# Reordering of the hand-off from the attention layer to the aggregation layer, with a fifth accumulation bank and a separate finish for the last row block

A Trainium2 kernel in raw Bass, reviewed for correctness before it was run.

## The reference

~~~python
import numpy as np
import jax
import jax.numpy as jnp
def _softmax(x, axis=-1):
    return jax.nn.softmax(x, axis=axis)
def _gelu(x):
    return jax.nn.gelu(x, approximate=True)
def _silu(x):
    return jax.nn.silu(x)
def _sigmoid(x):
    return jax.nn.sigmoid(x)
def _layernorm(x, axis=-1, eps=1e-05):
    m = jnp.mean(x, axis=axis, keepdims=True)
    v = jnp.var(x, axis=axis, keepdims=True)
    return (x - m) / jnp.sqrt(v + eps)
def _scatter_add(tgt, idx, src, axis=0):
    return tgt.at[idx].add(src)
def _segment_sum(src, seg, n):
    return jax.ops.segment_sum(src, seg, n)
kernel_name = 'mk_adj_preln_d2_adj_r2_1d5219'
def setup_inputs(seed: int=0):
    np.random.seed(seed)
    _w = jnp.asarray
    def _rec_inputs():
        import jax
        import jax.numpy as jnp
        _gk = jax.random.key(seed)
        x = -0.0002928 + 1 * jax.random.normal(jax.random.fold_in(_gk, 1), (2048, 256), jnp.float32)
        _a = jax.random.bernoulli(jax.random.fold_in(_gk, 2), 0.0078125, (2048, 2048))
        _a = jnp.logical_or(_a, jnp.swapaxes(_a, -1, -2))
        _a = jnp.logical_or(_a, jnp.eye(2048, dtype=bool))
        _af = _a.astype(jnp.float32)
        _af = _af * jax.random.uniform(jax.random.fold_in(_gk, 3), (2048, 2048), jnp.float32, 0.05, 1000000000.0)
        adj = _af
        return (x, adj)
    x, adj = _rec_inputs()
    def _L0_gnn_setup():
        import jax, jax.numpy as jnp
        import numpy as np
        N_HEADS = 4
        N_HIDDEN = 256
        SLOPE = 0.01
        NEG = -1000000000.0
        key = jax.random.key(seed)
        k1, k2, k3, k4 = jax.random.split(key, 4)
        N, F_IN = (4096, 256)
        h = jax.random.normal(k1, (N, F_IN), dtype=jnp.float32)
        W = jax.random.normal(k2, (F_IN, N_HIDDEN * N_HEADS), dtype=jnp.float32) * 0.05
        a = jax.random.normal(k3, (N_HEADS, 2 * N_HIDDEN, 1), dtype=jnp.float32) * 0.05
        adj_mat = jnp.where(jax.random.uniform(k4, (N, N)) < 0.01, 0.0, NEG).astype(jnp.float32)
        return {'h': h, 'adj_mat': adj_mat, 'W': W, 'a': a}
    _L0_gnn_all = _L0_gnn_setup()
    _L0_gnn_in = {k: v for k, v in _L0_gnn_all.items() if k in ('W', 'a')}
    del _L0_gnn_all
    def _L1_gnn_setup():
        import jax, jax.numpy as jnp
        import numpy as np
        N = 4096
        F_IN = 256
        F_OUT = 256
        DENSITY = 0.01
        key = jax.random.key(seed)
        k_x, k_adj, k_w, k_b = jax.random.split(key, 4)
        input_features = jax.random.normal(k_x, (N, F_IN), dtype=jnp.float32)
        adj = (jax.random.uniform(k_adj, (N, N)) < DENSITY).astype(jnp.float32)
        idx = jnp.arange(N)
        adj = adj.at[idx, idx].set(1.0)
        W = jax.random.normal(k_w, (F_IN, F_OUT), dtype=jnp.float32) / np.sqrt(F_IN)
        b = jax.random.normal(k_b, (F_OUT,), dtype=jnp.float32) * 0.01
        return {'input_features': input_features, 'adj': adj, 'W': W, 'b': b}
    _L1_gnn_all = _L1_gnn_setup()
    _L1_gnn_in = {k: v for k, v in _L1_gnn_all.items() if k in ('W', 'b')}
    del _L1_gnn_all
    return {'x': x, 'adj': adj, 'L0_gnn_W': _L0_gnn_in['W'], 'L0_gnn_a': _L0_gnn_in['a'], 'L1_gnn_W': _L1_gnn_in['W'], 'L1_gnn_b': _L1_gnn_in['b']}
def reference(x, adj, L0_gnn_W, L0_gnn_a, L1_gnn_W, L1_gnn_b):
    import jax
    import jax.numpy as jnp
    def _L0_gnn_ref(h, adj_mat, W, a):
        import jax, jax.numpy as jnp
        import numpy as np
        N_HEADS = 4
        N_HIDDEN = 256
        SLOPE = 0.01
        NEG = -1000000000.0
        N = h.shape[0]
        ht = (h @ W).reshape(N, N_HEADS, N_HIDDEN).transpose(1, 0, 2)
        a_src = a[:, :N_HIDDEN, 0]
        a_dst = a[:, N_HIDDEN:, 0]
        src = jnp.einsum('hnd,hd->hn', ht, a_src)
        dst = jnp.einsum('hnd,hd->hn', ht, a_dst)
        e = jax.nn.leaky_relu(src[:, :, None] + dst[:, None, :], SLOPE) + adj_mat[None]
        att = jax.nn.softmax(e, axis=-1)
        h_prime = jnp.einsum('hij,hjd->hid', att, ht)
        return h_prime.mean(axis=0)
    def _L1_gnn_ref(input_features, adj, W, b):
        import jax, jax.numpy as jnp
        import numpy as np
        N = 4096
        F_IN = 256
        F_OUT = 256
        DENSITY = 0.01
        A = (adj != 0).astype(input_features.dtype)
        hidden = input_features @ W + b
        deg = jnp.sum(A, axis=0)
        return A @ hidden / deg[:, None]
    h = jnp.maximum(_layernorm(x, axis=-1), 0.0)
    x = x + _L0_gnn_ref(h, adj, L0_gnn_W, L0_gnn_a)
    h = jnp.maximum(_layernorm(x, axis=-1), 0.0)
    x = x + _L1_gnn_ref(h, adj, L1_gnn_W, L1_gnn_b)
    return x
_drawn_inputs = setup_inputs
def setup_inputs(seed=0):
    import zlib
    import numpy as np
    out = dict(_drawn_inputs(seed))
    spreads = {}
    factors = {'L1_gnn_b': 6.897}
    for name, (base, spread) in spreads.items():
        noise = np.random.default_rng([zlib.crc32(name.encode()), seed]).standard_normal(out[name].shape)
        drawn = base * np.exp(spread * noise) if base else spread * noise
        out[name] = jnp.asarray(drawn.astype(out[name].dtype))
    for name, factor in factors.items():
        out[name] = (out[name] * factor).astype(out[name].dtype)
    return out
~~~

## The kernel before

This version passed the check below.

Parts that the change does not touch are left out, as marked.

~~~python
from contextlib import ExitStack
import concourse.bass as bass
from concourse import mybir
P = 128
N = 2048
F = 256
HEADS = 4
NB = N // P
FK = F // P
UNITS = NB * HEADS
CH = NB // 2
BUFS = 4
BANK = 512
SLOPE = 0.01
EPS = 1e-5
P_SCALE = 2.0 ** 15
H_SCALE = 2.0 ** 11
W_SCALE = 2.0 ** 15
HT_SCALE = 2.0 ** -19
OUT_SCALE = 1.0 / (HEADS * P_SCALE * H_SCALE * W_SCALE * HT_SCALE)
def gnn_kernel(nc, x, adj, w0, a0, w1, b1, out):
    fp32 = mybir.dt.float32
# ... lines 23 to 27 left out
    ALU = mybir.AluOpType
    ACT = mybir.ActivationFunctionType
    AX0 = mybir.AxisListType
    x1_dram = nc.dram_tensor("x1_scratch", (N, F), fp32, kind="Internal").ap()
    hid_dram = nc.dram_tensor("hidden_scratch", (N, F), fp32, kind="Internal").ap()
    dst_dram = nc.dram_tensor("dst_scratch", (HEADS, N), fp32, kind="Internal").ap()
# ... lines 34 to 38 left out
    with ctx:
# ... lines 40 to 53 left out
        D = place("dst_rows", [P, HEADS, N], fp32)
        AT = place("mask_t", [P, NB, CH, P, 2], u8)
        H = place("h_w_split", [P, HEADS, NB, 2 * F], fp16)
        E = place("logits", [P, HEADS - 1, N], fp32)
        ADJ = place("adj_rows", [P, 2, N], fp32)
        PA = place("probs_hi", [P, 2, N], fp16)
        PB = place("probs_lo", [P, 2, N], fp16)
        TA = place("probs_hi_t", [P, 2, NB, P], fp16)
        TB = place("probs_lo_t", [P, 2, NB, P], fp16)
# ... lines 63 to 66 left out
        DP = place("dst_pieces", [P, BANK], bf16)
        ident = place("ident", [P, P], fp32)
        src = place("src_bias", [P, UNITS], fp32)
        SEL = place("pick_rows", [P, HEADS], bf16)
# ... lines 71 to 83 left out
        MRL = alias("mask_rows_last", [P, N], u8, "logits", 2 * N)
        MTF = alias("mask_t_first", [P, 2, CH, P, 2], u8, "logits")
        ONES = place("ones", [P, 2], bf16)
# ... lines 87 to 89 left out
        HID = alias("hidden", [P, F], fp32, "x1_norm")
        XA = alias("x_all", [P, NB, F], fp32, "logits")
        WR = alias("w0_raw", [P, FK, HEADS * F], fp32, "dst_rows", 4 * 2 * N)
        WT = alias("w0_t", [P, HEADS, FK, FK, P], fp32, "dst_rows", 4 * 3 * N)
        WAX = alias("wa_spread", [P, FK, 4, P], fp32, "dst_rows", 4 * N)
        HT = alias("h_t", [P, FK, N], fp32, "probs_hi")
        SD = alias("src_dst_rows", [P, BANK], fp32, "probs_hi_t")
        DS = alias("dst_split", [P, BANK], fp32, "adj_rows", 4 * N)
        WS = alias("w0_split", [P, 2, FK, HEADS * F], fp16, "mask_t", 4 * N)
        HS = alias("h_split", [P, 2, FK, N], fp16, "mask_t", 8 * N)
        o = 0
        AX = alias("a_columns", [P, 4, HEADS, FK], fp32, "x1_norm", o)
        o += 4 * 4 * HEADS * FK
        AR = alias("a_rows", [2 * HEADS * FK, P], fp32, "x1_norm", o)
        o += 4 * P
        MV = alias("x_mean_var", [P, NB, 2], fp32, "x1_norm", o)
        o += 4 * NB * 2
        VE = alias("x_var_eps", [P, NB], fp32, "x1_norm", o)
        o += 4 * NB
        RS = alias("x_rstd", [P, NB], fp32, "x1_norm", o)
        o += 4 * NB
        MB = alias("x_bias", [P, NB], fp32, "x1_norm", o)
        o += 4 * NB
        WM = alias("w_max", [P, 8], fp32, "x1_norm", o)
        o += 4 * 8
        ST = alias("x_stats", [P, NB, 6], fp32, "x1")
        HN1L = alias("x1_norm_last", [P, F], fp32, "logits", 8 * N)
        HT1L = alias("h1_t_last", [P, FK, P], fp32, "logits", 8 * N + 4 * F)
        HIDL = alias("hidden_last", [P, F], fp32, "logits", 8 * N + 8 * F)
        DGC = alias("deg_counts", [P, N], bf16, "logits", 8 * N + 16 * F)
        MCX = alias("mask_columns_next", [P, 1, NB, P], f32r, "logits", 4 * N)
# ... lines 121 to 126 left out
        def row_buffers(b):
            return (HN1L, HT1L, HIDL) if isinstance(b, int) and b == NB - 1 else (HN1, HT1, HID)
        def mask_of(q, j):
            return MCX[:, q - BUFS, :, :] if isinstance(q, int) and q == BUFS else MC[:, j, :, :]
        HIN = alias("hidden_in", [P, CH, 2, F], fp32, "adj_rows")
        HO = alias("hidden_split", [P, NB, 2 * F], f32r, "dst_rows")
        X1R = alias("x1_in", [P, CH, 2, F], fp32, "h_w_split")
        MC = alias("mask_columns", [P, BUFS, NB, P], f32r, "probs_hi")
        OH = alias("out_half", [P, BUFS, F], fp32, "h_w_split", 4 * NB * F)
        OX = alias("out_half_x1", [P, BUFS, F], fp32, "h_w_split", 4 * NB * F + 4 * BUFS * F)
        OUT = alias("out_rows", [P, 2, F], fp32, "h_w_split", 4 * NB * F + 8 * BUFS * F)
        rdeg = alias("rdeg", [P, NB], fp32, "h_w_split", 4 * NB * F + 10 * BUFS * F + 4 * NB)
        def psum(name, cols):
            return ctx.enter_context(nc.psum_tensor(name, [P, cols], fp32))
        R = psum("ps_relu", N)
        Q = psum("ps_q", N)
        PW = [Q[:, BANK * j:BANK * (j + 1)] for j in range(4)]
        ACC, PHB, PGB = PW[0:2], PW[2], PW[3]
        PH, PG = PHB[:, 0:F], PGB[:, 0:F]
        DGP = ACC[0][:, 0:NB]
        PP = [Q[:, 0:2 * BANK], Q[:, 2 * BANK:4 * BANK]]
        AXP = PGB[:, 0:2 * HEADS * FK].rearrange("p (h s c) -> p h s c", h=HEADS, s=2)
        MAXT, MAXB = R[0:1, 0:P], R[:, BANK:BANK + 2]
        WAP = R[:, 2 * BANK:2 * BANK + FK * 4 * HEADS].rearrange("p (k q h) -> p k q h", k=FK, q=4)
        DSP, SRT = R[:, 2 * BANK:3 * BANK], R[:, 3 * BANK:4 * BANK]
        AC = [R[:, BANK * j:BANK * (j + 1)] for j in range(BUFS)]
        def sem(name):
            return ctx.enter_context(nc.semaphore(name))
        x_in = [sem(f"x_in{g}") for g in range(4)]
        w0_in, a0_in, w1_in, b1_in = sem("w0_in"), sem("a0_in"), sem("w1_in"), sem("b1_in")
        adj_in, xres_in = [sem("adj_in0"), sem("adj_in1")], sem("xres_in")
        x1_stored, hid_stored = sem("x1_stored"), sem("hid_stored")
        hid_in = [sem(f"hid_in{n}") for n in range(4)]
        x1_in, out_stored = [sem(f"x1_in{n}") for n in range(3)], [sem("out_stored0"), sem("out_stored1")]
        dst_stored, dst_in = sem("dst_stored"), [sem(f"dst_in{h}") for h in range(HEADS)]
        zeroed, ident_ready, power_ready = sem("zeroed"), sem("ident_ready"), sem("power_ready")
        vec_step = sem("vec_step")
        x_veps_ready = sem("x_veps_ready")
        x_var_ready, x_rstd_ready, x_bias_ready = sem("x_var_ready"), sem("x_rstd_ready"), sem("x_bias_ready")
# ... lines 166 to 201 left out
        PARTS = [(0, 3), (3, 6), (6, 7), (7, 8)]
        GROUPS = 2 * NB
        def has(u):
            return not isinstance(u, int) or 0 <= u < UNITS
        def past(u, least):
            return not isinstance(u, int) or u >= least
        def block_loop(eng, body, first=4, last=2):
# ... lines 209 to 213 left out
            for ib in range(NB - last, NB):
                body(ib, ib % 2)
        def final(ib):
            return isinstance(ib, int) and ib == NB - 1
        def logits_of(h, parity):
# ... lines 219 to 221 left out
        def _(sp):
# ... lines 223 to 235 left out
            def store_hidden(b):
                sp.wait_ge(hid_ready, b + 1)
                passed(b)
                sp.dma_start(hid_dram[bass.ds(b * P, P), :], row_buffers(b)[2][:, :]).then_inc(hid_stored, 16)
            def store_x1(b):
                sp.wait_ge(x1_ready, b + 1)
                passed(b)
                sp.dma_start(x1_dram[bass.ds(b * P, P), :], X1[:, :]).then_inc(x1_stored, 16)
            def load_residual(b):
                if past(b, 1):
                    sp.wait_ge(norm1_ready, b)
                    passed(b)
                    sp.wait_ge(x1_stored, 16 * b)
                    passed(b)
                sp.dma_start(X1[:, :], x[bass.ds(b * P, P), :]).then_inc(xres_in, 16)
            def load_adj(ib, parity):
                if isinstance(ib, int) and ib == 1:
                    sp.wait_ge(pieces_ready, 1)
                else:
                    sp.wait_ge(probs_lo_ready, 4 * ib - 4)
                    passed(ib)
                sp.dma_start(ADJ[:, parity, :], adj[bass.ds(ib * P, P), :]).then_inc(adj_in[parity], 16)
            def transpose_hi(u, e):
                sp.wait_ge(probs_hi_ready, u + 1)
# ... lines 260 to 264 left out
            def transpose_lo(u, e):
                sp.wait_ge(probs_lo_ready, u + 1)
                passed(u)
                if past(u, 2):
                    sp.wait_ge(unit_multiplied, u - 1)
                    passed(u)
                sp.dma_start_transpose(TB[:, e, :, :], PB[:, e, :]).then_inc(lo_in[e], 16)
            def transpose_mask(b):
                sp.wait_ge(mask_rows_ready, b + 1)
                if b < 2:
                    sp.wait_ge(probs_lo_ready, UNITS - 3)
                else:
                    sp.wait_ge(mask_in[b % 2], 16 * (b // 2))
                rows = mask_t(b // 2, b % 2).rearrange("p b c i t -> p (b c i t)")
                sp.dma_start_transpose(rows.bitcast(u16).rearrange("p (c i) -> p c i", c=CH),
                                       mask_rows_of(b).bitcast(u16)).then_inc(mask_in[b % 2], 16)
            def load_hidden(n):
                lo, hi = PARTS[n]
                sp.wait_ge(hid_stored, 32 * hi)
                sp.dma_start(HIN[:, lo:hi, :, :], paired(hid_dram)[:, lo:hi, :, :]).then_inc(hid_in[n], 16)
            def slot(ib, h, parity):
                u = 4 * ib + h
                if has(u + 2):
                    transpose_hi(u + 2, h % 2)
                if h == 1 and past(ib, 2):
                    store_hidden(ib - 2)
                if h == 1 and past(ib, 1):
                    store_x1(ib - 1)
                if h == 3 and not final(ib):
                    load_residual(ib)
                if has(u + 2):
                    transpose_lo(u + 2, h % 2)
                if h == 1 and not (isinstance(ib, int) and ib + 2 >= NB):
                    load_adj(ib + 2, parity)
                if isinstance(ib, int) and ib == NB - 2 and h == 3:
                    transpose_mask(0)
                    transpose_mask(1)
                if isinstance(ib, int) and ib == NB - 2 and h == 1:
                    sp.wait_ge(probs_lo_ready, UNITS - 4)
                    load_hidden(0)
                if final(ib) and h == 1:
                    load_residual(ib)
                    transpose_mask(2)
                    transpose_mask(3)
                    sp.wait_ge(probs_lo_ready, UNITS)
                    load_hidden(1)
            sp.wait_ge(sd_ready, 1)
            for c in range(4):
                sp.dma_start(dst_dram[:, BANK * c:BANK * (c + 1)], SD[32 * c:32 * c + HEADS, :])\
                    .then_inc(dst_stored, 16)
            sp.wait_ge(dst_stored, 64)
            def load_dst(h):
                sp.dma_start(D[:, h, :], dst_dram[h, :].partition_broadcast(P)).then_inc(dst_in[h], 16)
            load_dst(1)
            sp.wait_ge(w_lo_ready, 2)
            load_dst(2)
            load_dst(3)
            load_dst(0)
            load_adj(1, 1)
            transpose_hi(0, 0)
            transpose_lo(0, 0)
            transpose_hi(1, 1)
            transpose_lo(1, 1)
            def body(ib, parity):
                for h in range(HEADS):
                    slot(ib, h, parity)
            block_loop(sp, body)
            load_hidden(2)
            sp.wait_ge(unit_multiplied, UNITS - 3)
            sp.wait_ge(x1_stored, 16 * (NB - 2))
            sp.dma_start(X1R[:, 0:2, :, :], paired(x1_dram)[:, 0:2, :, :]).then_inc(x1_in[0], 16)
            transpose_mask(4)
            store_hidden(NB - 2)
            store_x1(NB - 1)
            transpose_mask(5)
            transpose_mask(6)
            store_hidden(NB - 1)
            load_hidden(3)
            sp.dma_start(X1R[:, 2:CH - 1, :, :], paired(x1_dram)[:, 2:CH - 1, :, :]).then_inc(x1_in[1], 16)
            sp.wait_ge(x1_stored, 16 * NB)
            sp.dma_start(X1R[:, CH - 1:CH, :, :], paired(x1_dram)[:, CH - 1:CH, :, :]).then_inc(x1_in[2], 16)
            def store(c, t):
                sp.wait_ge(out_ready, 2 * c + t + 1)
                if not isinstance(c, int):
                    passed(c)
                rows = paired(out)[:, bass.ds(c, 1), t, :].rearrange("p b f -> p (b f)")
                sp.dma_start(rows, OUT[:, t, :]).then_inc(out_stored[t], 16)
            for b in range(7, 10):
                transpose_mask(b)
            for q in range(4):
                store(q // 2, q % 2)
                if q < 3:
                    transpose_mask(10 + 2 * q)
                    transpose_mask(11 + 2 * q)
            with sp.Fori(2, CH) as c:
                for t in range(2):
                    store(c, t)
            for t in range(2):
                sp.wait_ge(out_stored[t], 16 * CH)
        @block.gpsimd
        def _(pool):
            nc.gpsimd.memset(ident[:, :], 0.0).then_inc(zeroed, 1)
            nc.gpsimd.memset(power[:, :], -0.5).then_inc(power_ready, 1)
            pool.wait_ge(zeroed, 1)
            nc.gpsimd.affine_select(out=ident[:, :], in_=ident[:, :], compare_op=ALU.not_equal, fill=1.0,
                                    base=0, pattern=[[-1, P]], channel_multiplier=1).then_inc(ident_ready, 1)
# ... lines 371 to 373 left out
            for g in range(4):
                c = slice(4 * g, 4 * g + 4)
                pool.wait_ge(x_var_ready, g + 1)
                nc.gpsimd.tensor_scalar(VE[:, c], MV[:, c, 1], EPS, None, ALU.add).then_inc(x_veps_ready, 1)
                pool.wait_ge(x_veps_ready, g + 1)
                nc.gpsimd.tensor_tensor(RS[:, c], VE[:, c], power[:, :], ALU.pow).then_inc(x_rstd_ready, 1)
            def rstd_of(b):
                pool.wait_ge(mv_ready, b + 1)
                pool.sem_inc(passed_pool, 1)
                nc.gpsimd.tensor_scalar(veps[:, :], mv[:, 1:2], EPS, None, ALU.add).then_inc(veps_ready, 1)
                pool.wait_ge(veps_ready, b + 1)
                pool.sem_inc(passed_pool, 1)
# ... lines 386 to 389 left out
            def half_x1(c, t, j):
                q = 2 * c + t
                pool.wait_ge(out_half_ready, q + 1)
                pool.sem_inc(passed_pool, 1)
                if past(q, BUFS):
                    pool.wait_ge(out_ready, q - BUFS + 1)
                    pool.sem_inc(passed_pool, 1)
                res = X1R[:, bass.ds(c, 1), t, :].rearrange("p b f -> p (b f)")
                nc.gpsimd.tensor_tensor(OX[:, j, :], OH[:, j, :], res, ALU.add).then_inc(half_x1_ready, 1)
            pool.wait_ge(x1_in[0], 16)
            for j in range(BUFS):
                half_x1(j // 2, j % 2, j)
            pool.wait_ge(x1_in[1], 16)
            with pool.Fori(1, NB // BUFS - 1) as quad:
                for j in range(BUFS):
                    half_x1(2 * quad + j // 2, j % 2, j)
            for j in range(BUFS):
                if j == 2:
                    pool.wait_ge(x1_in[2], 16)
                half_x1(CH - 2 + j // 2, j % 2, j)
        @block.scalar
        def _(act):
            nc.scalar.dma_start(AR[:, :], a0.rearrange("h d o -> (h d o)").rearrange("(r d) -> r d", d=P))\
                .then_inc(a0_in, 16)
            def a_columns():
                act.wait_ge(a_turned, 1)
                for q in range(4):
                    last = nc.scalar.activation(AX[:, q, :, :], AXP[:, :, 0 if q == 3 else 1, :], ACT.Copy)
                last.then_inc(a_ready, 1)
# ... lines 419 to 424 left out
            def w_columns(half):
                act.wait_ge(w_turned, half + 1)
                nc.scalar.activation(WT[:, 2 * half:2 * half + 2, :, :, :].rearrange("p h k d c -> p (h k d c)"),
                                     R[:, 2 * BANK * half:2 * BANK * (half + 1)], ACT.Copy).then_inc(wt_ready, 1)
            def h_columns(g):
                act.wait_ge(h_transposed, g + 1)
# ... lines 431 to 434 left out
            def h_high(g):
                c = slice(4 * g * P, (4 * g + 4) * P)
                act.wait_ge(ht_ready, g + 1)
                nc.scalar.activation(HS[:, 0, :, c], HT[:, :, c], ACT.Copy, scale=H_SCALE).then_inc(h_hi_ready, 1)
            def w_high(pair):
                c = slice(2 * F * pair, 2 * F * (pair + 1))
                act.wait_ge(w_scale_ready, 1)
                nc.scalar.activation(WS[:, 0, :, c], WR[:, :, c], ACT.Copy, scale=w_scale[:, :]).then_inc(w_hi_ready, 1)
            a_columns()
            h_relu(1)
# ... lines 445 to 453 left out
            act.wait_ge(sd_summed, 1)
            nc.scalar.activation(SD[:, :], DSP, ACT.Copy).then_inc(sd_ready, 1)
            h_high(2)
            act.wait_ge(src_transposed, 1)
            nc.scalar.activation(
                src[:, :].rearrange("p (c q h) -> p c q h", c=4, h=HEADS),
                SRT.rearrange("p (q c r) -> p c q r", q=4, c=4)[:, :, :, 3 * HEADS:4 * HEADS],
                ACT.Copy, scale=(1.0 - SLOPE) / SLOPE).then_inc(src_ready, 1)
            h_high(3)
            w_high(1)
            def hw_high(g):
                pair, b = g // NB, g % NB
                act.wait_ge(hw_summed, g + 1)
                nc.scalar.activation(H[:, 2 * pair:2 * pair + 2, b, 0:F],
                                     PW[g % 4][:, :].rearrange("p (h f) -> p h f", h=2),
                                     ACT.Copy, scale=HT_SCALE).then_inc(hw_hi_ready, 1)
            def relu_term(u, h):
                rows = D[:, h, :]
# ... lines 472 to 481 left out
                nc.scalar.activation(R[:, :], rows, ACT.Relu, scale=(1.0 - SLOPE) / SLOPE,
                                     bias=src[:, bass.ds(u, 1)]).then_inc(relu_ready, 1)
            def exp(u, h, parity):
                rows = logits_of(h, parity)
# ... lines 486 to 490 left out
            def high(v, k, h, parity):
# ... lines 492 to 494 left out
                nc.scalar.activation(PA[:, h % 2, :], logits_of(h, parity), ACT.Copy, scale=rinv[:, h:h + 1])\
                    .then_inc(probs_hi_ready, 1)
            def h1_relu(b):
                act.wait_ge(h1_transposed, b + 1)
                nc.scalar.activation(row_buffers(b)[1][:, :, :], PH.rearrange("p (k c) -> p k c", k=FK),
                                     ACT.Relu).then_inc(h1_ready, 1)
            def slot(ib, h, parity):
# ... lines 502 to 510 left out
                if final(ib) and h == 2:
                    hidden_high(0)
                    act.wait_ge(counts_ready, NB)
                    act.wait_ge(probs_lo_ready, UNITS - 1)
                    nc.scalar.activation(DGC[:, :], mask_slot(1), ACT.Copy).then_inc(counts_cast, 1)
                    cast(0, 0, 0)
                if final(ib) and h == 3:
                    cast(0, 1, 1)
                    h1_relu(ib - 1)
            def cast(c, t, j):
                q = 2 * c + t
                if isinstance(q, int) and q == BUFS:
                    act.wait_ge(probs_lo_ready, UNITS)
                elif past(q, BUFS):
                    act.wait_ge(out_summed, q - BUFS + 1)
                    act.sem_inc(passed_act, 1)
                elif q < 2:
                    act.wait_ge(probs_lo_ready, UNITS)
                    for e in range(2):
                        act.wait_ge((hi_in, lo_in)[q][e], 16 * UNITS // 2)
                else:
                    act.wait_ge((hi_multiplied, unit_multiplied)[q - 2], UNITS)
                for half in range(2):
                    act.wait_ge(mask_in[half], 16 * (c + 1) if isinstance(c, int) else 16 * CH)
                    rows = mask_t(c, half)[:, :, :, t::2, :].rearrange("p b c m s -> p (b c) s m")
                    last = nc.scalar.activation(
                        mask_of(q, j)[:, :, half * P // 2:(half + 1) * P // 2].rearrange("p (c s) m -> p c s m", s=2),
                        rows, ACT.Copy)
                last.then_inc(cast_ready, 1)
            def hidden_high(n):
                lo, hi = PARTS[n]
                act.wait_ge(hid_in[n], 16)
                nc.scalar.activation(HO[:, 2 * lo:2 * hi, 0:F], HIN[:, lo:hi, :, :].rearrange("p c t f -> p (c t) f"),
                                     ACT.Copy).then_inc(hid_hi_ready, 1)
            for g in range(3):
                hw_high(g)
# ... lines 547 to 565 left out
            high(1, 0, 1, 0)
            for g in range(20, 23):
                hw_high(g)
            relu_term(4, 0)
            hw_high(23)
            exp(3, 3, 0)
            for g in range(24, GROUPS):
                hw_high(g)
            def body(ib, parity):
                for h in range(HEADS):
                    slot(ib, h, parity)
            block_loop(act, body)
            cast(1, 0, 2)
            hidden_high(1)
            cast(1, 1, 3)
            hidden_high(2)
            h1_relu(NB - 1)
            cast(2, 0, 0)
            hidden_high(3)
            def out_half(q, j):
                if past(q, BUFS):
                    act.wait_ge(half_x1_ready, q - BUFS + 1)
                act.wait_ge(rdeg_ready, 1)
                act.wait_ge(out_summed, q + 1)
                if not isinstance(q, int):
                    act.sem_inc(passed_act, 1)
                nc.scalar.activation(OH[:, j, :], AC[j][:, F:2 * F], ACT.Copy,
                                     scale=rdeg[:, bass.ds(q, 1)]).then_inc(out_half_ready, 1)
            for j in range(BUFS):
                out_half(j, j)
                if j >= 1:
                    cast((j + BUFS) // 2, j % 2, j)
            with act.Fori(1, NB // BUFS - 1) as quad:
                for j in range(BUFS):
                    out_half(BUFS * quad + j, j)
                    cast(2 * quad + 2 + j // 2, j % 2, j)
            for j in range(BUFS):
                out_half(NB - BUFS + j, j)
        @block.tensor
        def _(pe):
            def keep_warm(n):
                for _ in range(n):
                    nc.tensor.matmul(SRT[:, 0:P], ident[:, :], ident[:, :], start=True, stop=True)
            def turn_h(g):
                pe.wait_ge(h_ready[g], 1)
# ... lines 611 to 627 left out
            pe.wait_ge(a0_in, 16)
            nc.tensor.transpose(PGB[:, 0:2 * HEADS * FK], AR[:, :], ident[0:2 * HEADS * FK, 0:2 * HEADS * FK]).then_inc(a_turned, 1)
            turn_h(0)
            pe.wait_ge(w0_in, 16)
# ... lines 632 to 642 left out
            pe.wait_ge(w_max_ready, 1)
            nc.tensor.transpose(MAXT, WM[:, 0:1], ident[:, :]).then_inc(w_max_turned, 1)
            pe.wait_ge(wt_ready, 2)
            for h in range(HEADS):
# ... lines 647 to 703 left out
            def multiply(u, k, ib, h, parity):
                e = h % 2
                pe.wait_ge(hi_in[e], 16 * (k + 1))
                if h == 0 and past(ib, 2):
                    pe.wait_ge(x1_ready, ib - 1)
                for b in range(NB):
                    if b == NB // 2 and has(u + 4):
# ... lines 711 to 714 left out
            def multiply_low(k, h, parity):
                e = h % 2
                pe.wait_ge(lo_in[e], 16 * (k + 1))
                for b in range(NB):
                    last = nc.tensor.matmul(ACC[parity][:, F:2 * F], TB[:, e, b, :], H[:, h, b, 0:F],
                                            start=False, stop=(h == HEADS - 1 and b == NB - 1))
                last.then_inc(unit_multiplied, 1)
            def transpose_h1(b):
                pe.wait_ge(norm1_ready, b + 1)
# ... lines 724 to 728 left out
                last.then_inc(h1_transposed, 1)
            def hidden(b):
                pe.wait_ge(h1_ready, b + 1)
                if past(b, 1):
# ... lines 733 to 753 left out
                    spread_dst0()
                if g % 5 == 0 and 1 <= g // 5 <= 4:
                    seed(g // 5 - 1, g // 5 - 1)
            pe.wait_ge(hw_lo_ready, GROUPS)
            pe.wait_ge(w1_in, 16)
            def body(ib, parity):
                for h in range(HEADS):
                    slot(ib, h, parity)
            block_loop(pe, body)
            def aggregate(q, j, lo=0, hi=NB):
                if lo == 0:
                    pe.wait_ge(cast_ready, q + 1)
                    if past(q, BUFS):
                        pe.wait_ge(out_ready, q - BUFS + 1)
                for b in range(lo, hi):
                    last = nc.tensor.matmul(AC[j], mask_of(q, j)[:, b, :], HO[:, b, :],
                                            start=(b == 0), stop=(b == NB - 1))
                if hi == NB:
                    last.then_inc(out_summed, 1)
            split = [2 * hi for lo, hi in PARTS]
            pe.wait_ge(hid_lo_ready, 1)
            aggregate(0, 0, 0, split[0])
            hidden(NB - 2)
            pe.wait_ge(counts_cast, 1)
            pe.wait_ge(ones_ready, 1)
            pe.wait_ge(x1_ready, NB - 1)
            for q in range(NB):
                last = nc.tensor.matmul(DGP[:, q:q + 1],
                                        DGC[:, :].rearrange("p (c m t) -> p c t m", c=CH, t=2)[:, q // 2, q % 2, :],
                                        ONES[:, 0:1], start=True, stop=True)
            last.then_inc(deg_summed, 1)
            for j in range(1, BUFS):
                aggregate(j, j, 0, split[0])
            transpose_h1(NB - 1)
            pe.wait_ge(hid_lo_ready, 2)
            aggregate(0, 0, split[0], split[1])
            hidden(NB - 1)
            for j in range(1, BUFS):
                aggregate(j, j, split[0], split[1])
            pe.wait_ge(hid_lo_ready, 3)
            for j in range(BUFS):
                aggregate(j, j, split[1], split[2])
            pe.wait_ge(hid_lo_ready, 4)
            for j in range(BUFS):
                aggregate(j, j, split[2], NB)
            for j in range(BUFS):
                aggregate(BUFS + j, j)
            with pe.Fori(2, NB // BUFS) as quad:
                for j in range(BUFS):
                    aggregate(BUFS * quad + j, j)
        @block.vector
        def _(vec):
            chain = [0]
            def link(ins):
                chain[0] += 1
                ins.then_inc(vec_step, 1)
                vec.wait_ge(vec_step, chain[0])
            def x_bias(g):
# ... lines 812 to 830 left out
            def mask_rows(ib, parity):
                vec.wait_ge(adj_in[parity], 8 * (ib - parity) + 16)
                if final(ib):
                    vec.wait_ge(probs_lo_ready, UNITS - 3)
                if not isinstance(ib, int):
                    vec.sem_inc(passed_vec, 1)
# ... lines 837 to 856 left out
            def w_low(pair):
                c = slice(2 * F * pair, 2 * F * (pair + 1))
                vec.wait_ge(w_hi_ready, pair + 1)
                nc.vector.scalar_tensor_tensor(WS[:, 1, :, c], WR[:, :, c], w_scale[:, :], WS[:, 0, :, c],
                                               ALU.mult, ALU.subtract).then_inc(w_lo_ready, 1)
            def h_low(g):
                c = slice(4 * g * P, (4 * g + 4) * P)
                vec.wait_ge(h_hi_ready, g + 1)
                nc.vector.scalar_tensor_tensor(HS[:, 1, :, c], HT[:, :, c], H_SCALE, HS[:, 0, :, c],
                                               ALU.mult, ALU.subtract).then_inc(h_lo_ready, 1)
            def pieces():
                vec.wait_ge(sd_ready, 1)
                rest = SD[:, :]
                for late in (late1, late2):
                    link(nc.vector.tensor_scalar(DP[:, :], rest, 1.0, None, ALU.mult))
                    link(nc.vector.scalar_tensor_tensor(DS[:, :], DP[:, :], late[:, :], rest, ALU.mult, ALU.add))
                    rest = DS[:, :]
                nc.vector.tensor_scalar(DP[:, :], rest, 1.0, None, ALU.mult).then_inc(pieces_ready, 1)
            x_stats(0)
            x_stats(1)
# ... lines 877 to 889 left out
            nc.vector.tensor_scalar(out_scale[:, :], MAXB[:, 0:1], OUT_SCALE, None, ALU.mult)
            nc.vector.tensor_scalar(w_scale[:, :], MAXB[:, 1:2], W_SCALE, None, ALU.mult).then_inc(w_scale_ready, 1)
            vec.wait_ge(wa_zeroed, 1)
            vec.wait_ge(wa_summed, 1)
# ... lines 894 to 903 left out
            def hw_low(g):
                pair, b = g // NB, g % NB
                vec.wait_ge(hw_hi_ready, g + 1)
                nc.vector.scalar_tensor_tensor(H[:, 2 * pair:2 * pair + 2, b, F:2 * F],
                                               PW[g % 4][:, :].rearrange("p (h f) -> p h f", h=2), HT_SCALE,
                                               H[:, 2 * pair:2 * pair + 2, b, 0:F],
                                               ALU.mult, ALU.subtract).then_inc(hw_lo_ready, 1)
            def logits(u, ib, h, parity):
                if h == 0:
# ... lines 913 to 923 left out
            def low(v, k, h, parity):
# ... lines 925 to 927 left out
                nc.vector.scalar_tensor_tensor(PB[:, h % 2, :], logits_of(h, parity), rinv[:, h:h + 1],
                                               PA[:, h % 2, :], ALU.mult, ALU.subtract).then_inc(probs_lo_ready, 1)
            def row_inverse(u, h):
                vec.wait_ge(probs_ready, u + 1)
                if past(u, HEADS):
                    vec.wait_ge(probs_lo_ready, u - HEADS + 1)
                nc.vector.tensor_scalar(rsum[:, h:h + 1], rsum[:, h:h + 1], 1.0 / P_SCALE, None,
                                        ALU.mult).then_inc(rsum_ready, 1)
                vec.wait_ge(rsum_ready, u + 1)
                if not isinstance(u, int):
                    vec.sem_inc(passed_vec, 1)
                nc.vector.reciprocal(rinv[:, h:h + 1], rsum[:, h:h + 1]).then_inc(rinv_ready, 1)
            def x1_sum(b, parity):
                vec.wait_ge(xres_in, 16 * (b + 1))
                vec.wait_ge(unit_multiplied, 4 * b + 4)
                nc.vector.scalar_tensor_tensor(X1[:, :], ACC[parity][:, F:2 * F], out_scale[:, :], X1[:, :],
                                               ALU.mult, ALU.add).then_inc(x1_half_ready, 1)
                vec.wait_ge(x1_half_ready, b + 1)
                if not isinstance(b, int):
                    vec.sem_inc(passed_vec, 1)
                nc.vector.scalar_tensor_tensor(X1[:, :], ACC[parity][:, 0:F], out_scale[:, :], X1[:, :],
                                               ALU.mult, ALU.add).then_inc(x1_ready, 1)
            def x1_stats(b):
                vec.wait_ge(x1_ready, b + 1)
                nc.vector.bn_stats(stat[:, :], X1[:, :]).then_inc(stat_ready, 1)
                vec.wait_ge(stat_ready, b + 1)
# ... lines 954 to 956 left out
            def norm1(b):
# ... lines 958 to 960 left out
                nc.vector.tensor_scalar(row_buffers(b)[0][:, :], X1[:, :], mv[:, 0:1], rstd[:, 0:1], ALU.subtract, ALU.mult)\
                    .then_inc(norm1_ready, 1)
            def hidden(b):
                vec.wait_ge(hid_summed, b + 1)
                nc.vector.tensor_tensor(row_buffers(b)[2][:, :], PG, B1[:, :], ALU.add).then_inc(hid_ready, 1)
            def slot(ib, h, parity):
                u = 4 * ib + h
# ... lines 968 to 987 left out
            def hidden_low(n):
                lo, hi = PARTS[n]
                vec.wait_ge(hid_hi_ready, n + 1)
                nc.vector.tensor_tensor(HO[:, 2 * lo:2 * hi, F:2 * F],
                                        HIN[:, lo:hi, :, :].rearrange("p c t f -> p (c t) f"),
                                        HO[:, 2 * lo:2 * hi, 0:F], ALU.subtract).then_inc(hid_lo_ready, 1)
            hw_low(0)
            h_low(2)
# ... lines 996 to 1021 left out
            low(1, 0, 1, 0)
            for g in range(22, GROUPS):
                hw_low(g)
            def body(ib, parity):
                for h in range(HEADS):
                    slot(ib, h, parity)
            block_loop(vec, body, last=4)
            x1_sum(NB - 1, 1)
            x1_stats(NB - 1)
            hidden(NB - 2)
            norm1(NB - 1)
            hidden_low(1)
            hidden_low(2)
            vec.wait_ge(deg_summed, 1)
            vec.wait_ge(unit_multiplied, UNITS - 2)
            nc.vector.reciprocal(rdeg[:, :], DGP).then_inc(rdeg_ready, 1)
            hidden(NB - 1)
            hidden_low(3)
            def finish(c, t, j):
                q = 2 * c + t
                if past(c, 1):
                    vec.wait_ge(out_stored[t], 16 * c)
                vec.wait_ge(rdeg_ready, 1)
                vec.wait_ge(half_x1_ready, q + 1)
                if not isinstance(q, int):
                    vec.sem_inc(passed_vec, 1)
                nc.vector.scalar_tensor_tensor(OUT[:, t, :], AC[j][:, 0:F], rdeg[:, bass.ds(q, 1)], OX[:, j, :],
                                               ALU.mult, ALU.add).then_inc(out_ready, 1)
            for j in range(BUFS):
                finish(j // 2, j % 2, j)
            with vec.Fori(1, NB // BUFS - 1) as quad:
                for j in range(BUFS):
                    finish(2 * quad + j // 2, j % 2, j)
            for j in range(BUFS):
                finish(CH - 2 + j // 2, j % 2, j)
_INS = ["x", "adj", "L0_gnn_W", "L0_gnn_a", "L1_gnn_W", "L1_gnn_b"]
def kernel(**inputs):
    import numpy as np
    import concourse.bacc as bacc
    from concourse.bass_utils import run_bass_kernel_spmd
    nc = bacc.Bacc("TRN2", target_bir_lowering=False, num_devices=1)
    arrays, args = {}, []
    for name in _INS:
        a = np.ascontiguousarray(inputs[name])
        arrays["in_" + name] = a
        args.append(nc.dram_tensor("in_" + name, a.shape, mybir.dt.from_np(a.dtype), kind="ExternalInput").ap())
    out = nc.dram_tensor("out_0", (N, F), mybir.dt.float32, kind="ExternalOutput").ap()
    gnn_kernel(nc, *args, out)
    return run_bass_kernel_spmd(nc, [arrays], core_ids=[0]).results[0]["out_0"]
~~~

## The change

The change shortens the tail of the kernel, where attention over the last blocks overlaps the second layer's mask aggregation. Mask transposes, hidden loads and residual loads are reordered on the sync queue. Aggregation of block 4 starts early in the idle bank `ACC[1]`, and the last hidden block is produced sooner. The last output block skips the GpSimd hop: the vector engine adds the residual to its half of the sums itself, then adds the scalar engine's half.

~~~diff
--- before.py
+++ after.py
@@ -149,8 +149,10 @@
         MAXT, MAXB = R[0:1, 0:P], R[:, BANK:BANK + 2]
         WAP = R[:, 2 * BANK:2 * BANK + FK * 4 * HEADS].rearrange("p (k q h) -> p k q h", k=FK, q=4)
         DSP, SRT = R[:, 2 * BANK:3 * BANK], R[:, 3 * BANK:4 * BANK]
         AC = [R[:, BANK * j:BANK * (j + 1)] for j in range(BUFS)]
+        def sums_of(q, j):
+            return ACC[1] if isinstance(q, int) and q == BUFS else AC[j]
         def sem(name):
             return ctx.enter_context(nc.semaphore(name))
         x_in = [sem(f"x_in{g}") for g in range(4)]
         w0_in, a0_in, w1_in, b1_in = sem("w0_in"), sem("a0_in"), sem("w1_in"), sem("b1_in")
@@ -296,19 +298,19 @@
                     transpose_lo(u + 2, h % 2)
                 if h == 1 and not (isinstance(ib, int) and ib + 2 >= NB):
                     load_adj(ib + 2, parity)
                 if isinstance(ib, int) and ib == NB - 2 and h == 3:
-                    transpose_mask(0)
-                    transpose_mask(1)
-                if isinstance(ib, int) and ib == NB - 2 and h == 1:
                     sp.wait_ge(probs_lo_ready, UNITS - 4)
                     load_hidden(0)
+                if final(ib) and h == 0:
+                    transpose_mask(0)
                 if final(ib) and h == 1:
                     load_residual(ib)
+                    transpose_mask(1)
+                    sp.wait_ge(probs_lo_ready, UNITS)
+                    load_hidden(1)
                     transpose_mask(2)
                     transpose_mask(3)
-                    sp.wait_ge(probs_lo_ready, UNITS)
-                    load_hidden(1)
             sp.wait_ge(sd_ready, 1)
             for c in range(4):
                 sp.dma_start(dst_dram[:, BANK * c:BANK * (c + 1)], SD[32 * c:32 * c + HEADS, :])\
                     .then_inc(dst_stored, 16)
@@ -329,34 +331,33 @@
                 for h in range(HEADS):
                     slot(ib, h, parity)
             block_loop(sp, body)
             load_hidden(2)
-            sp.wait_ge(unit_multiplied, UNITS - 3)
-            sp.wait_ge(x1_stored, 16 * (NB - 2))
-            sp.dma_start(X1R[:, 0:2, :, :], paired(x1_dram)[:, 0:2, :, :]).then_inc(x1_in[0], 16)
             transpose_mask(4)
+            store_x1(NB - 1)
             store_hidden(NB - 2)
-            store_x1(NB - 1)
             transpose_mask(5)
             transpose_mask(6)
             store_hidden(NB - 1)
+            transpose_mask(7)
             load_hidden(3)
+            sp.wait_ge(unit_multiplied, UNITS - 3)
+            sp.wait_ge(x1_stored, 16 * NB)
+            sp.dma_start(X1R[:, 0:2, :, :], paired(x1_dram)[:, 0:2, :, :]).then_inc(x1_in[0], 16)
+            transpose_mask(8)
+            transpose_mask(9)
             sp.dma_start(X1R[:, 2:CH - 1, :, :], paired(x1_dram)[:, 2:CH - 1, :, :]).then_inc(x1_in[1], 16)
-            sp.wait_ge(x1_stored, 16 * NB)
             sp.dma_start(X1R[:, CH - 1:CH, :, :], paired(x1_dram)[:, CH - 1:CH, :, :]).then_inc(x1_in[2], 16)
             def store(c, t):
                 sp.wait_ge(out_ready, 2 * c + t + 1)
                 if not isinstance(c, int):
                     passed(c)
                 rows = paired(out)[:, bass.ds(c, 1), t, :].rearrange("p b f -> p (b f)")
                 sp.dma_start(rows, OUT[:, t, :]).then_inc(out_stored[t], 16)
-            for b in range(7, 10):
+            for b in range(10, NB):
                 transpose_mask(b)
             for q in range(4):
                 store(q // 2, q % 2)
-                if q < 3:
-                    transpose_mask(10 + 2 * q)
-                    transpose_mask(11 + 2 * q)
             with sp.Fori(2, CH) as c:
                 for t in range(2):
                     store(c, t)
             for t in range(2):
@@ -402,9 +403,9 @@
             pool.wait_ge(x1_in[1], 16)
             with pool.Fori(1, NB // BUFS - 1) as quad:
                 for j in range(BUFS):
                     half_x1(2 * quad + j // 2, j % 2, j)
-            for j in range(BUFS):
+            for j in range(BUFS - 1):
                 if j == 2:
                     pool.wait_ge(x1_in[2], 16)
                 half_x1(CH - 2 + j // 2, j % 2, j)
         @block.scalar
@@ -574,13 +575,13 @@
             def body(ib, parity):
                 for h in range(HEADS):
                     slot(ib, h, parity)
             block_loop(act, body)
+            hidden_high(1)
             cast(1, 0, 2)
-            hidden_high(1)
+            h1_relu(NB - 1)
             cast(1, 1, 3)
             hidden_high(2)
-            h1_relu(NB - 1)
             cast(2, 0, 0)
             hidden_high(3)
             def out_half(q, j):
                 if past(q, BUFS):
@@ -588,15 +589,18 @@
                 act.wait_ge(rdeg_ready, 1)
                 act.wait_ge(out_summed, q + 1)
                 if not isinstance(q, int):
                     act.sem_inc(passed_act, 1)
-                nc.scalar.activation(OH[:, j, :], AC[j][:, F:2 * F], ACT.Copy,
+                nc.scalar.activation(OH[:, j, :], sums_of(q, j)[:, F:2 * F], ACT.Copy,
                                      scale=rdeg[:, bass.ds(q, 1)]).then_inc(out_half_ready, 1)
             for j in range(BUFS):
                 out_half(j, j)
                 if j >= 1:
                     cast((j + BUFS) // 2, j % 2, j)
-            with act.Fori(1, NB // BUFS - 1) as quad:
+            for j in range(BUFS):
+                out_half(BUFS + j, j)
+                cast(BUFS + j // 2, j % 2, j)
+            with act.Fori(2, NB // BUFS - 1) as quad:
                 for j in range(BUFS):
                     out_half(BUFS * quad + j, j)
                     cast(2 * quad + 2 + j // 2, j % 2, j)
             for j in range(BUFS):
@@ -762,12 +766,12 @@
             block_loop(pe, body)
             def aggregate(q, j, lo=0, hi=NB):
                 if lo == 0:
                     pe.wait_ge(cast_ready, q + 1)
-                    if past(q, BUFS):
+                    if past(q, BUFS + 1):
                         pe.wait_ge(out_ready, q - BUFS + 1)
                 for b in range(lo, hi):
-                    last = nc.tensor.matmul(AC[j], mask_of(q, j)[:, b, :], HO[:, b, :],
+                    last = nc.tensor.matmul(sums_of(q, j), mask_of(q, j)[:, b, :], HO[:, b, :],
                                             start=(b == 0), stop=(b == NB - 1))
                 if hi == NB:
                     last.then_inc(out_summed, 1)
             split = [2 * hi for lo, hi in PARTS]
@@ -775,29 +779,31 @@
             aggregate(0, 0, 0, split[0])
             hidden(NB - 2)
             pe.wait_ge(counts_cast, 1)
             pe.wait_ge(ones_ready, 1)
-            pe.wait_ge(x1_ready, NB - 1)
+            pe.wait_ge(x1_ready, NB)
             for q in range(NB):
                 last = nc.tensor.matmul(DGP[:, q:q + 1],
                                         DGC[:, :].rearrange("p (c m t) -> p c t m", c=CH, t=2)[:, q // 2, q % 2, :],
                                         ONES[:, 0:1], start=True, stop=True)
             last.then_inc(deg_summed, 1)
-            for j in range(1, BUFS):
-                aggregate(j, j, 0, split[0])
+            aggregate(1, 1, 0, split[0])
             transpose_h1(NB - 1)
+            aggregate(2, 2, 0, split[0])
+            hidden(NB - 1)
+            aggregate(3, 3, 0, split[0])
             pe.wait_ge(hid_lo_ready, 2)
-            aggregate(0, 0, split[0], split[1])
-            hidden(NB - 1)
-            for j in range(1, BUFS):
+            for j in range(BUFS):
                 aggregate(j, j, split[0], split[1])
             pe.wait_ge(hid_lo_ready, 3)
             for j in range(BUFS):
                 aggregate(j, j, split[1], split[2])
+            aggregate(BUFS, 0, 0, split[0])
             pe.wait_ge(hid_lo_ready, 4)
             for j in range(BUFS):
                 aggregate(j, j, split[2], NB)
-            for j in range(BUFS):
+            aggregate(BUFS, 0, split[0], NB)
+            for j in range(1, BUFS):
                 aggregate(BUFS + j, j)
             with pe.Fori(2, NB // BUFS) as quad:
                 for j in range(BUFS):
                     aggregate(BUFS * quad + j, j)
@@ -1030,13 +1036,13 @@
             x1_stats(NB - 1)
             hidden(NB - 2)
             norm1(NB - 1)
             hidden_low(1)
+            hidden(NB - 1)
             hidden_low(2)
             vec.wait_ge(deg_summed, 1)
             vec.wait_ge(unit_multiplied, UNITS - 2)
             nc.vector.reciprocal(rdeg[:, :], DGP).then_inc(rdeg_ready, 1)
-            hidden(NB - 1)
             hidden_low(3)
             def finish(c, t, j):
                 q = 2 * c + t
                 if past(c, 1):
@@ -1044,17 +1050,31 @@
                 vec.wait_ge(rdeg_ready, 1)
                 vec.wait_ge(half_x1_ready, q + 1)
                 if not isinstance(q, int):
                     vec.sem_inc(passed_vec, 1)
-                nc.vector.scalar_tensor_tensor(OUT[:, t, :], AC[j][:, 0:F], rdeg[:, bass.ds(q, 1)], OX[:, j, :],
+                nc.vector.scalar_tensor_tensor(OUT[:, t, :], sums_of(q, j)[:, 0:F], rdeg[:, bass.ds(q, 1)], OX[:, j, :],
                                                ALU.mult, ALU.add).then_inc(out_ready, 1)
             for j in range(BUFS):
                 finish(j // 2, j % 2, j)
-            with vec.Fori(1, NB // BUFS - 1) as quad:
+            for j in range(BUFS):
+                finish(2 + j // 2, j % 2, j)
+            with vec.Fori(2, NB // BUFS - 1) as quad:
                 for j in range(BUFS):
                     finish(2 * quad + j // 2, j % 2, j)
-            for j in range(BUFS):
+            for j in range(BUFS - 1):
                 finish(CH - 2 + j // 2, j % 2, j)
+            def finish_last(q, j):
+                vec.wait_ge(x1_in[2], 16)
+                vec.wait_ge(out_summed, q + 1)
+                vec.wait_ge(half_x1_ready, q - BUFS + 1)
+                res = X1R[:, CH - 1, 1, :]
+                nc.vector.scalar_tensor_tensor(OX[:, j, :], AC[j][:, 0:F], rdeg[:, q:q + 1], res,
+                                               ALU.mult, ALU.add).then_inc(half_x1_ready, 1)
+                vec.wait_ge(half_x1_ready, q + 1)
+                vec.wait_ge(out_half_ready, q + 1)
+                vec.wait_ge(out_stored[1], 16 * (CH - 1))
+                nc.vector.tensor_tensor(OUT[:, 1, :], OX[:, j, :], OH[:, j, :], ALU.add).then_inc(out_ready, 1)
+            finish_last(NB - 1, BUFS - 1)
 _INS = ["x", "adj", "L0_gnn_W", "L0_gnn_a", "L1_gnn_W", "L1_gnn_b"]
 def kernel(**inputs):
     import numpy as np
     import concourse.bacc as bacc
~~~

## The check

The check is the build for the chip, then a run in the instruction-level simulator with its race detector on. The run must end, and the outputs must be finite and agree with the reference within bounds. The ways it can end:

A. it passes
B. a data race: two accesses to the same memory (SBUF, PSUM or DRAM) that nothing orders, a PSUM bank conflict among them
C. a semaphore race: a wait that different increments can meet, or an increment or clear that is not ordered with a wait and can change what the wait sees
D. deadlock or hang: instructions wait on each other for ever, whether the build finds the cycle, the simulator stops, or the run times out
E. NaN or inf turns up in an output or on the way
F. wrong values: finite, but they differ from the reference by more than the check allows
G. a read of memory that was never written or still holds another tile's data, or an access out of bounds
H. the build refuses the kernel: no space, an operand or instruction that the hardware rules do not allow, or a check of the builder such as low-precision accumulation
I. the chip stops the program with an error

## The review, before the run

**Least trusted: `finish_last(15, 3)`.** In the ordinary `finish`, the vector engine waits `half_x1_ready >= q + 1`. GpSimd raises that only after `out_half_ready >= q + 1`. So the scalar engine's read of `AC[j][:, F:2 * F]` always ends before the vector engine reads `AC[j][:, 0:F]`.

`finish_last` breaks that chain. Before reading `AC[3][:, 0:F]` it waits for `x1_in[2] >= 16`, `out_summed >= 16` and `half_x1_ready >= 12`. The scalar engine's `out_half(15, 3)` waits for `half_x1_ready >= 12`, `rdeg_ready` and `out_summed >= 16`, then reads `AC[3][:, F:2 * F]`. Both are released by the same matmul.

`vec.wait_ge(out_half_ready, q + 1)` stands only before the final `tensor_tensor`, after the PSUM read. `AC[3]` is exactly one 512-column fp32 bank, so two engines read one bank on all partitions with nothing ordering them. The bytes are disjoint and both accesses are reads. The Trainium skill's page "PSUM — Partial Sum Buffer" still counts this as a collision, ScalarE read against VectorE read at disjoint columns included. Whether it is reported depends on whether the race detector also counts read against read.

**`half_x1_ready` has two incrementers.** GpSimd now gives 15 (q = 0..14) and the vector engine gives the 16th. `finish` for q = 14 has already waited for 15, so the vector increment follows every GpSimd one. The scalar wait for 12 cannot be met wrongly.

**Other buffers of `finish_last`.**
- `OX[:, 3]` was last read by the vector engine at q = 11, and the wait for `out_summed >= 16` covers that read, since the PE waited `out_ready >= 12` before aggregate 15.
- `OH[:, 3]` is read after `out_half_ready >= 16`.
- `OUT[:, 1]` waits `out_stored[1] >= 112`, the seven stores c = 0..6.
- `out_ready` still reaches 16 for the last store.

**`ACC[1]` for q = 4.** Its last reader is `x1_sum(15, 1)`, and the PE now waits `x1_ready >= NB` first. `DGP` lies in `ACC[0]`, another bank. `aggregate`, `out_half` and `finish` all see an integer q = 4, because both consumer loops are unrolled through q = 7. q = 8 returns to `AC[0]` after `out_ready >= 5`. Dropping the `out_ready` wait for q = 4 alone is right.

**Loop coverage.**
- Scalar: `out_half` 0–3, 4–7, one trip for 8–11, then 12–15. Casts reach q = 15.
- Vector: 0–3, 4–7, 8–11, 12–14, then 15.
- GpSimd: 0–3, 4–11, 12–14.

**Mask transposes.** Each waits for the previous one of its parity, so at most one per `mask_in` semaphore is in flight. The integer waits of 80 and 96 for c = 4, 5 therefore name exact transposes. Transposes 10–15 need no output, so moving them ahead of the stores makes no cycle.

**Deadlock.** `cast(0, 0, 0)` now needs `transpose_mask(1)`, which follows `load_residual(15)` and hence `norm1(14)`. Nothing shown makes that depend on a later scalar instruction. The PE order `transpose_h1(15)`, aggregate 2, `hidden(15)`, aggregate 3 matches the scalar order cast 2, `h1_relu(15)`, cast 3. `store_hidden(15)` precedes `load_hidden(3)`, and `store_x1(15)` precedes the wait for 256.

**Aliases.**
- `load_hidden(0)` keeps `probs_lo_ready >= 60`, which frees `ADJ[:, 0]`.
- `load_hidden(1)` waits for 64, so the earlier `hidden_high(1)` may overwrite `dst_rows`.
- `X1R` keeps `unit_multiplied >= 61` and now waits for all sixteen x1 stores.
- `MCX`, `DGC` and the last-block row buffers do not overlap.

**Numerics.** The last block only reassociates three fp32 terms. Shapes and dtypes agree, and no new uninitialised read appears.

Every other suspicion closes. The unordered pair of reads on `AC[3]` does not.

Chances: A 39%, B 48%, C 5%, D 4%, E 0.5%, F 1.5%, G 1%, H 0.5%, I 0.5%.

Forecast: B

## The result

The version failed with a data race.

~~~text
PsumBankConflict: PSUM bank conflict (core 0): DVE READ(ps_relu) and the earlier Activation READ(ps_relu) both use PSUM bank 3, partitions 0-31, and nothing orders them: the earlier instruction is Activation instruction #316 and engine DVE is only synchronized with Activation instructions through #315. Two engines may not access one 2048-byte PSUM bank within the same 32-partition quadrant at the same time, reads included and whether or not their bytes overlap (here partitions 0-127 on Activation and 0-127 on DVE): the bank is one single-ported RAM per partition and the hardware does not arbitrate. On trn2 the NEFF runs to completion and NRT reports TRAINIUM_NC_ERROR_TYPE_PSUM_COLLISION (NRT_EXEC_COMPLETED_WITH_ERR, code 1004), a colliding read can return corrupted data and a colliding Activation or DVE write is mostly dropped; measured for every pairing of a PE write, an Activation read or write and a DVE read or write in one block, clean across quadrants and across banks. Order the two with a semaphore wait, or put them on different banks. (neuron-cc's scheduler fences such pairs, in a pass concourse does not run; Tile serializes the accesses to each PSUM bank.)
Prior Instruction I-1427 : ACT Activation wait:S[out_summed]>=16 out=[dt.float32@out_half_98_set+768:[[1024, 128], [1, 256]]] in=[dt.float32@ps_relu_set+1792:[[2048, 128], [1, 256]], 0, dt.float32@rdeg_101_set+15:[[16, 128], [1, 1]], 0] func=ActivationFunctionType.Copy  update:S[out_half_ready]++1
Current Instruction I-4419 : DVE TensorScalarPtr wait:S[half_x1_ready]>=12 out=[dt.float32@out_half_x1_99_set+768:[[1024, 128], [1, 256]]] in=[dt.float32@ps_relu_set+1536:[[2048, 128], [1, 256]], dt.float32@rdeg_101_set+15:[[16, 128], [1, 1]], dt.float32@x1_in_96_set+3840:[[4096, 128], [1, 256]]] op0=AluOpType.mult reverse0=False op1=AluOpType.add reverse1=False apply_transpose=False is_tensor_scalar_addr=False is_scalar_tensor_tensor=True is_tensor_tensor_scan=False negate_second_output=False  update:S[half_x1_ready]++1
~~~

## The repair

A later version passed the same check. Against the failing version:

~~~diff
--- before.py
+++ after.py
@@ -597,19 +597,19 @@
                 if j >= 1:
                     cast((j + BUFS) // 2, j % 2, j)
             for j in range(BUFS):
                 out_half(BUFS + j, j)
                 cast(BUFS + j // 2, j % 2, j)
             with act.Fori(2, NB // BUFS - 1) as quad:
                 for j in range(BUFS):
                     out_half(BUFS * quad + j, j)
                     cast(2 * quad + 2 + j // 2, j % 2, j)
-            for j in range(BUFS):
+            for j in range(BUFS - 1):
                 out_half(NB - BUFS + j, j)
         @block.tensor
         def _(pe):
             def keep_warm(n):
                 for _ in range(n):
                     nc.tensor.matmul(SRT[:, 0:P], ident[:, :], ident[:, :], start=True, stop=True)
             def turn_h(g):
                 pe.wait_ge(h_ready[g], 1)
                 if g >= 2:
@@ -1056,30 +1056,27 @@
             for j in range(BUFS):
                 finish(j // 2, j % 2, j)
             for j in range(BUFS):
                 finish(2 + j // 2, j % 2, j)
             with vec.Fori(2, NB // BUFS - 1) as quad:
                 for j in range(BUFS):
                     finish(2 * quad + j // 2, j % 2, j)
             for j in range(BUFS - 1):
                 finish(CH - 2 + j // 2, j % 2, j)
-            def finish_last(q, j):
+            def half_x1_last(q, j):
                 vec.wait_ge(x1_in[2], 16)
                 vec.wait_ge(out_summed, q + 1)
-                vec.wait_ge(half_x1_ready, q - BUFS + 1)
-                res = X1R[:, CH - 1, 1, :]
-                nc.vector.scalar_tensor_tensor(OX[:, j, :], AC[j][:, 0:F], rdeg[:, q:q + 1], res,
+                vec.wait_ge(half_x1_ready, q)
+                nc.vector.scalar_tensor_tensor(OX[:, j, :], AC[j][:, F:2 * F], rdeg[:, q:q + 1],
+                                               X1R[:, CH - 1:CH, 1, :].rearrange("p b f -> p (b f)"),
                                                ALU.mult, ALU.add).then_inc(half_x1_ready, 1)
-                vec.wait_ge(half_x1_ready, q + 1)
-                vec.wait_ge(out_half_ready, q + 1)
-                vec.wait_ge(out_stored[1], 16 * (CH - 1))
-                nc.vector.tensor_tensor(OUT[:, 1, :], OX[:, j, :], OH[:, j, :], ALU.add).then_inc(out_ready, 1)
-            finish_last(NB - 1, BUFS - 1)
+            half_x1_last(NB - 1, BUFS - 1)
+            finish(CH - 1, 1, BUFS - 1)
 _INS = ["x", "adj", "L0_gnn_W", "L0_gnn_a", "L1_gnn_W", "L1_gnn_b"]
 def kernel(**inputs):
     import numpy as np
     import concourse.bacc as bacc
     from concourse.bass_utils import run_bass_kernel_spmd
     nc = bacc.Bacc("TRN2", target_bir_lowering=False, num_devices=1)
     arrays, args = {}, []
     for name in _INS:
         a = np.ascontiguousarray(inputs[name])
~~~

## Which parts matter

Each of these was run through the same check:

- only the part of the repair at lines 606 to 606 (from `for j in range(BUFS):`) of the failing version: deadlocked ("DeadlockException: Deadlock detected! / simulate(): machine quiescent with 5 timeline(s) still parked — deadlock: /   core 0 I-4418: parked on SemWait { wait: SyncWait { sync_type: semaphore, id: 201, ant_name: Some("out_half_ready"), wait_mode: sem_ge_imm, wait_value: Some(16), wait_reg: None }, receive_overhead_ns: 11 }")
- only the part of the repair at lines 1065 to 1076 (from `def finish_last(q, j):`) of the failing version: failed with a data race, as before

## Why

**The fault.** For the last row block, `finish_last(NB - 1, BUFS - 1)` has the vector engine read `AC[3][:, 0:F]`. Before that read it waits only for these:

- `vec.wait_ge(x1_in[2], 16)`
- `vec.wait_ge(out_summed, q + 1)`, which is 16
- `vec.wait_ge(half_x1_ready, q - BUFS + 1)`, which is 12

The scalar engine still runs `out_half(15, 3)`, which reads `AC[3][:, F:2 * F]`. It waits for `half_x1_ready >= 12`, `rdeg_ready` and `out_summed >= 16`. The same last matmul raises `out_summed` to 16, which both reads wait for. `vec.wait_ge(out_half_ready, q + 1)` stands after the vector engine's PSUM read, so it orders only the SBUF read of `OH`.

`AC[3]` is 512 fp32 columns of `R`, which is one bank. The message's offsets agree: `ps_relu_set+1792` is 3·512 + 256 on the scalar side, and `ps_relu_set+1536` is 3·512 on the vector side. `rdeg_101_set+15` on both sides fixes q = 15.

**Why only the last block.** In `finish`, the vector engine waits `half_x1_ready >= q + 1`. GpSimd raises that after `pool.wait_ge(out_half_ready, q + 1)`, so the scalar read ends first. The change cut GpSimd's last loop to `range(BUFS - 1)`, which took q = 15 out of that chain.

The vector engine last learned of scalar progress in `finish` for q = 14, through `half_x1_ready >= 15`. That orders it after `out_half(14, 2)`, the activation just before `out_half(15, 3)` in the scalar code. This fits "only synchronized with Activation instructions through #315" against "#316".

**The repair.** It has two parts, and the runs show that neither suffices alone.

- *Scalar part.* `for j in range(BUFS - 1):` drops `out_half(15, 3)`, so the scalar engine no longer reads bank 3 for q = 15. Run alone, it deadlocked. In the scalar block the last increment of `out_half_ready` is now the 15th. In the vector block, `finish_last` does its first operation, waits `half_x1_ready >= 16`, then waits `out_half_ready >= 16`. No instruction is left to give the 16th. The `tensor_tensor` behind that wait would raise `out_ready` to 16, and on the sync queue the last `store` waits for that value.
- *Vector part.* `half_x1_last` computes the `F:2 * F` half plus the residual into `OX[:, 3]`. `finish(CH - 1, 1, BUFS - 1)` then adds the `0:F` half. Run alone, it raced as before, because the scalar engine still reads bank 3.

Together they are a cure, not a silencing. Both reads of bank 3 are on the vector engine, the second after `half_x1_ready >= 16`, and nothing waits on a 16th `out_half_ready`.

**What has nothing to do with it.** `vec.wait_ge(half_x1_ready, q)` asks for 15, which `finish` for q = 14 has already seen. Writing the residual as `X1R[:, CH - 1:CH, 1, :].rearrange(...)` names the same bytes. The repair leaves the rest of the change alone (`sums_of`, the transposes and loads, the early q = 4), and that version passed.

**A smaller repair, not run.** Moving `vec.wait_ge(out_half_ready, q + 1)` above the `scalar_tensor_tensor` would order the two reads. None of `out_half(15, 3)`'s waits needs the 16th `half_x1_ready`, so no cycle is visible.

**Not settled.** No run shows whether, or for how long, the two reads overlap. The other parked timelines of the deadlock are not printed.

## On a chip

Harm is to be expected if the two reads overlap in time: the Trainium skill's page "PSUM — Partial Sum Buffer" reports that a ScalarE read and a VectorE read of one bank and quadrant, disjoint columns included, raise `PSUM_COLLISION` (status 1004) and that colliding reads mostly return wrong data. Both 256-column reads of bank 3 wait for one `out_summed` increment, so they can start together where it is the last of their waits to be met. This kernel was not run on a chip.

## The review in hindsight

The review was right in both letter and place. The deciding step was to compare the new finish with the ordinary one, wait by wait: "`vec.wait_ge(out_half_ready, q + 1)` stands only before the final `tensor_tensor`, after the PSUM read." It also noted that both reads are released by the same matmul and that `AC[3]` is exactly one bank. The tool message confirms the bank and the missing order; that both reads wait for the same matmul is seen in the code.

One point was left open too long: "Whether it is reported depends on whether the race detector also counts read against read." That doubt kept 39% on a pass. The PSUM page it cited already counts reads against reads, as the review itself said, and outcome B of the check names a PSUM bank conflict. The detector's message then settled the point: "reads included and whether or not their bytes overlap". The ordinary `finish` and `out_half` also read disjoint columns of one bank, but there the order came through GpSimd, so the earlier pass was no evidence that such pairs are tolerated.

The checks on `half_x1_ready`, `ACC[1]`, the mask transposes and the aliases held: the repaired version keeps the lines for the last three, keeps GpSimd and then the vector engine as the incrementers of `half_x1_ready`, and passes.

## What to carry to other kernels

When a change takes an engine out of a hand-off chain, list every order that the chain gave by way of that engine, not only the data it carried. Here the GpSimd step also kept the scalar and vector reads of one PSUM bank apart. Check PSUM by bank and quadrant, with unordered reads by two engines counting as a conflict even on disjoint columns, and see that the wait stands before the PSUM access and not merely before the use of the result. When an instruction that increments a semaphore is dropped, find every wait that needs its increment: removing the scalar read alone deadlocked.
